# A change to a kernel

A Trainium2 kernel in raw Bass for eight cores. Each change is traced through the code before it is run; then its result is given, and at the end why.

## The inputs

From the reference program:

~~~python
kernel_name = 'mk_vit_tower_d1_tok_img256_r4_ca8fe8'
~~~

The reference program's inputs, by name, type and shape, before any split over the cores:

~~~text
x: float32 [16, 1, 224, 224]
L0_tok_W: float32 [64, 64]
L0_tok_b: float32 [64]
L0_attn_Wk: float32 [64, 64]
L0_attn_Wq: float32 [64, 64]
L0_attn_Wv: float32 [64, 64]
L0_attn_Wlr: float32 [64, 1]
L0_attn_blr: float32 [1]
L0_attn_Ws: float32 [2, 64, 64]
L0_attn_bs: float32 [2, 64]
L0_ffn_ln1_w: float32 [64]
L0_ffn_ln2_w: float32 [64]
L0_ffn_wq: float32 [64, 64]
L0_ffn_wk: float32 [32, 64]
L0_ffn_wv: float32 [32, 64]
L0_ffn_wo: float32 [64, 64]
L0_ffn_router_w: float32 [8, 64]
L0_ffn_w1: float32 [8, 170, 64]
L0_ffn_w2: float32 [8, 64, 170]
L0_ffn_w3: float32 [8, 170, 64]
~~~

## The kernel

This version passes the check below. Parts that the changes do not touch are left out, as marked.

~~~python
from contextlib import ExitStack
import numpy as np
import concourse.bass as bass
from concourse import mybir
F32 = mybir.dt.float32
F32R = mybir.dt.float32r
BF16 = mybir.dt.bfloat16
ALU = mybir.AluOpType
ACT = mybir.ActivationFunctionType
AX = mybir.AxisListType
IMAGES = 16
CORES = 8
OWN = IMAGES // CORES
SIDE = 28
TOK = SIDE * SIDE
TP = 112
NT = TOK // TP
D = 64
PATCH = 8
NH, NKV, HD = 4, 2, 16
# ... lines 21 to 28 left out
HALF = IMAGES * TOK // 2
WIDE = 512
GROUP_W = [WIDE] * (HALF // WIDE) + [HALF % WIDE]
GROUPS = len(GROUP_W)
GROUP_AT = [sum(GROUP_W[:g]) for g in range(GROUPS)]
CHUNK = 128
BANK = 512
# ... lines 36 to 44 left out
C_ID = 0
C_MEAN = C_ID + 128
C_LESS0 = C_MEAN + 128
C_HALF = C_LESS0 + D
# ... lines 49 to 53 left out
C_DEN = C_PAIR + PAIRS * 128
C_FOLD = C_DEN + 128
C_LOW64 = C_FOLD + 64
# ... lines 57 to 59 left out
C_ALL = C_RANK + NT * NE
F_TOK, F_KV, F_W1, F_W1T, F_KT, F_COLS = 0, D, 3 * D, 4 * D, 5 * D, 7 * D
F_BTOK, F_B0, F_B1, F_BLR, F_WLR = range(F_COLS, F_COLS + 5)
F_ALL = F_COLS + 5
def shape_constants():
# ... lines 65 to 67 left out
    for out in range(3):
        for r in range(128):
            part, d = (r % 64) // 16, r % 16
            src = (out * 2 + r // 64) * HD + d
            low = part % 2 if out < 2 else part // 2
            c[src, (C_SELL if low else C_SELH) + out * 128 + r] = 1
# ... lines 74 to 80 left out
    c[:, C_FOLD:C_FOLD + 64] = np.concatenate([np.eye(64), np.eye(64)])
# ... lines 82 to 89 left out
    for f in range(1, D):
        c[f, C_LESS0 + f] = 1
        c[0, C_LESS0 + f] = -1
# ... lines 93 to 99 left out
class Steps:
# ... lines 101 to 104 left out
    def link(self, ins):
        self.n += 1
        ins.then_inc(self.sem, 1)
        self.eng.wait_ge(self.sem, self.base + self.n)
def vit_block(nc, A):
    ctx = ExitStack()
    with ctx:
        def sb(name, shape, dt=F32):
            return ctx.enter_context(nc.sbuf_tensor(name, shape, dt))
        def sem(name):
            return ctx.enter_context(nc.semaphore(name))
        con = sb("con", [128, C_ALL])
# ... lines 117 to 121 left out
        ident = con[:, C_ID:C_ID + 128]
# ... lines 123 to 129 left out
        NV = NKV * HD
        NA = 2 * QK
# ... lines 132 to 139 left out
        wmh = sb("wmh", [128, 2 * PAIRS * PAIR_W], F32R)
        wml = sb("wml", [128, 2 * PAIRS * PAIR_W], F32R)
        w2 = sb("w2", [128, 3 * PAIRS, D])
        wo = sb("wo", [128, D])
        gacc = sb("gacc", [128, 2, D + 1])
# ... lines 145 to 151 stand in the diff
        x1_pair = sb("x1_pair", [TP, NT, OWN, D])
        h_of = [h_all[:, i, :, :] for i in range(OWN)]
        x1_of = [x1_pair[:, :, i, :] for i in range(OWN)]
        each = lambda name, shape, dt=F32: [sb(f"{name}_{i}", shape, dt) for i in range(OWN)]
        rows = [TP, NT, D]
# ... lines 157 to 166 left out
        def first(name, shape):
            return first_room.enter_context(nc.sbuf_tensor(name, shape, F32))
        wide = lambda name: first(name, [128, WIDE])
        fraw = first("fraw", [128, F_ALL])
        w_tok = first("w_tok", [128, 128])[:]
        w_z1, w_kw1, w_kmv, w_w1t, w_turn = [first(n, [128, D])[:] for n in ("w_z1", "w_kw1", "w_kmv", "w_w1t", "w_turn")]
        w_w1 = fraw[:, F_W1:F_W1 + D]
        halves = [slice(a, a + D) for a in (0, D)]
        fmean = first("fmean", [128, 1])
        bias_tok = first("bias_tok", [128, 1])
        half_bias = first("half_bias", [128, 3])
        x1f = first("x1f", [128, HALF])
        eps_ln = first("eps_ln", [128, 1])
        hsq, logv, rs1 = [[wide(f"{n}_{k}") for k in range(2)] for n in ("hsq", "logv", "rs1")]
        error, dz2f, dsum, dz1f = [wide(n) for n in ("error", "dz2f", "dsum", "dz1f")]
        si2, t2, si2m, u2 = [wide(n) for n in ("si2", "t2", "si2m", "u2")]
        alr_rows = first("alr_rows", [128, 2 * HALF // CHUNK])
        si1, u1 = [[wide(f"{n}_{k}") for k in range(2)] for n in ("si1", "u1")]
        t1, si1m = wide("t1"), wide("si1m")
        xs_rows = [first(f"xs_rows{k}", [128, 2 * WIDE // CHUNK, 2 * D]) for k in range(2)]
        dz_rows = first("dz_rows", [128, 2 * WIDE // CHUNK, 2 * D])
        mraw = first("mraw", [128, 2 * PAIRS * PAIR_W])
        own_mid = [first(f"own_mid{i}", rows) for i in range(OWN)]
        own_sq = [first(f"own_sq{i}", rows) for i in range(OWN)]
        first_room.close()
        h2, x2 = each("h2", rows), each("x2", rows)
# ... lines 193 to 195 left out
        sq2 = sb("sq2", rows)
# ... lines 197 to 206 left out
        xc, sg = [early_each(n, rows) for n in ("xc", "sg")]
        sq = sg
        xd = early_each("xd", [TP, NT, 2, D])
        xh, xs, qkh, qkl = [[early(f"{n}_{i}", [r, TOK], F32R) for i in range(OWN)]
                            for n, r in (("xh", 128), ("xs", 128), ("qkh", QK), ("qkl", QK))]
# ... lines 212 to 220 left out
        P = ctx.enter_context(nc.psum_tensor("P", [128, 8, BANK], F32))
        B_DZ, B_Z1, B_KMV, B_Z2, B_DA, B_XS = 0, 2, 3, 4, 5, 6
        GRAD_AT = BANK // 2
# ... lines 224 to 245 left out
        signals = {
# ... lines 247 to 249 left out
            "later_loaded": "each of LATER_LOADS has landed",
            "pool_set": "Pool: one memset done (Pool's own order)",
            "first_set": "Pool: the memsets that the first stage reads are done",
            "set_done": "Pool: the remaining memsets are done",
            "dve_steps": "DVE: one step of a chain of dependent DVE instructions done",
            "bias_ps": "PE: mean of the patch bias",
            "fold_w_ps": "PE: both layers' weights folded with the key projection",
            "less0_ps": "PE: Wk with feature 0's row taken off the others",
            "centre_ready": "DVE: centred patch weights and bias",
            "fw_ready": "DVE: the folded first-pass weights",
            "masks_ready": "DVE: selection, identity and causal mask copies",
            "high_parts": "ACT: high part of weight block n (SPLIT)",
            "weights_split": "DVE: low part of weight block n (SPLIT)",
# ... lines 263 to 289 left out
            "xs_turned": "PE: tokens (odd counts), silu of layer 1 (even counts) turned to rows",
            "xs_saved": "ACT: those rows in SBUF",
            "alr_ready": "ACT: tanh of the learning-rate logits",
            "dz_turned": "PE: a layer's gradient turned to rows",
            "dz_saved": "DVE: those rows times the learning rate",
            "grad_ps": "PE: group g added to the weight gradients",
            "gsum_ready": "DVE: gradient sums in SBUF",
            "gfold_ps": "PE: weight and bias gradients",
            "nws_ready": "DVE: updated weights and biases",
            "wz_ps": "PE: Wq times layer 1's new weights",
            "wz_pair_ready": "DVE: the same, block diagonal for two images",
            "w1_pair_ready": "DVE: layer 2's new weights, block diagonal",
            "query_ps": "PE: queries",
            "recall1_ps": "PE: layer 1's pre-activation",
            "recall_silu1": "ACT: its silu",
            "a1_ready": "DVE: layer 1's output",
            "recall2_ps": "PE: layer 2's pre-activation",
            "recall_silu2": "ACT: its silu",
            "recalled": "DVE: layer 2's output",
            "recalled_ps": "PE: the same turned to token rows",
            "qx_zero": "Pool: rows below the queries zeroed, then the normalised inputs x2",
# ... lines 311 to 313 left out
            "mxt_ps": "PE: a chunk's maxima as rows",
# ... lines 315 to 321 left out
            "den_ps": "PE: each head's sum on all its rows",
# ... lines 323 to 334 left out
            "xmh_ready": "ACT: its high part",
            "xm_ready": "DVE: high | low parts",
# ... lines 337 to 340 left out
            "wt_ps": "PE: the same turned to rows",
            "wth_ready": "ACT: their high part",
            "wts_ready": "DVE: high | low parts",
# ... lines 344 to 347 left out
            "bw_ps": "PE: a pair's routing weights on its rows",
# ... lines 349 to 352 left out
            "fold_ps": "PE: both experts of each pair summed, token rows",
# ... lines 354 to 356 left out
        S = {name: sem(name) for name in signals}
# ... lines 358 to 367 left out
        in_prepare = {
            "xd_ps": "PE: the same turned to features",
            "xh_ready": "ACT: its high part",
            "xs_ready": "DVE: high | low parts",
# ... lines 372 to 374 left out
            "qkh_ready": "ACT: its high part",
            "qkl_ready": "DVE: its low part",
            "v_high": "ACT: a key head's values, product of the high parts",
            "v_saved": "DVE: the values",
            "spread0_ps": "PE: chunk 0 of two heads' rows",
            "spread1_ps": "PE: chunk 1 of two heads' rows",
            "rows0_ready": "chunk 0 of those rows in SBUF",
            "rows1_ready": "chunk 1 of those rows in SBUF",
# ... lines 383 to 395 left out
        XT_BANK = B_DZ
        QUERY_BANK = [B_Z1, B_KMV]
        def spread_rows(eng, copy, i, o, c):
            dst, first, b = kx[i] if o == 2 else qx[i], 0 if o == 2 else 2 * o, spread_bank(i, o) + c
            eng.wait_ge(SP[i][f"spread{c}_ps"], o + 1)
            copy(dst[0:64, first, tok_cols(c)], P[0:64, b, 0:width(c)])
            copy(dst[0:64, first + 1, tok_cols(c)],
                 P[64:128, b, 0:width(c)]).then_inc(SP[i][f"rows{c}_ready"], 1)
        block = ctx.enter_context(nc.Block())
        D_AFTER, D_ROUTER = 2, 23
        SPLIT = [(araw[:, 0:NA], wah[:], wal[:], 0), (araw[:, NA:], wv[:, 0:NV], wv[:, NV:], 0),
                 (rraw[:], wr[:, 0:NB], wr[:, NB:], 1)]
# ... lines 408 to 413 stand in the diff
                       (rraw[0:64, :], A["router"]), (rraw[64:128, :], A["router"]),
                       (lnw[0:64, :], A["lnw"]), (lnw[64:128, :], A["lnw"]),
                       (mraw[0:64], A["w13"]), (mraw[64:128], A["w13"]), (w2[:], A["w2"]), (wo[:], A["wo"]))
        @block.sync
        def _(sp):
# ... lines 419 to 426 left out
            for dst, src in LATER_LOADS:
                sp.dma_start(dst, src).then_inc(S["later_loaded"], 16)
            for i in range(OWN):
                for c, (t0, t1) in enumerate(CHUNKS):
# ... lines 431 to 434 left out
        def _(pool):
# ... lines 436 to 438 left out
            settings = [(wz_pair[:], 0.0), (w1_pair[:], 0.0), (xs_rows[0][:, :, 0:1], 1.0), (xs_rows[1][:, :, 0:1], 1.0), (wt[:], 0.0)]
# ... lines 440 to 449 left out
            half = con[0:TP, C_HALF:C_HALF + NT]
            for i in range(OWN):
                pool.wait_ge(S["own_var"], i + 1)
                stats = st[i]
                nc.gpsimd.tensor_tensor(stats[:, 3, :], stats[:, 2, :], half, ALU.pow).then_inc(S["own_rstd"], 1)
            def rstd(stats, asked, given, count):
                pool.wait_ge(asked, count)
                nc.gpsimd.tensor_tensor(stats[:, 3, :], stats[:, 2, :], half, ALU.pow).then_inc(given, 1)
# ... lines 458 to 462 left out
            def prepare(i):
                if i:
# ... lines 465 to 469 left out
                    for k in range(OWN):
                        scale = st[k][:, 3, :].unsqueeze(2).broadcast_to(rows)
# ... lines 472 to 478 left out
            def scores(i):
                for n, (kb, q0, q1) in enumerate(PIECES):
# ... lines 481 to 501 left out
            def experts(j):
                for n in range(27):
                    if n % 3 == 2 and n > 2:
                        g = n // 3 - 1
                        c, p = g // PAIRS, g % PAIRS
                        w, cols = width(c), tok_cols(c)
# ... lines 508 to 514 left out
                        before = zz[:, 0, 0:w] if p == 1 else zacc[:, cols]
                        ins = nc.gpsimd.tensor_tensor(zacc[:, cols], before, zz[:, g % 2, 0:w], ALU.add)
                        ins.then_inc(S["z_added"], 2 if p == 1 else 1)
# ... lines 518 to 521 left out
        def _(pe):
            mm = nc.tensor.matmul
            def transposes(src, rows, b, ready):
                for c, (t0, t1) in enumerate(CHUNKS):
                    for t in range(t0, t1):
                        last = nc.tensor.transpose(P[0:rows, b + c, (t - t0) * TP:(t - t0 + 1) * TP],
                                                   src(t), ident[0:TP, 0:TP])
                    last.then_inc(ready, 1)
            pe.wait_ge(S["loaded"], 16 * len(FIRST_LOADS))
            pe.wait_ge(S["first_set"], 1)
            mm(P[:, 4, 0:1], con[:, C_MEAN:C_MEAN + 128], fraw[:, F_BTOK:F_BTOK + 1],
               start=True, stop=True).then_inc(S["bias_ps"], 1)
# ... lines 534 to 541 stand in the diff
                last.then_inc(ready, 1)
            def own_tokens(i):
                pe.wait_ge(S["own_in"], 32)
                if OWN_FROM + i >= 2:
                    pe.wait_ge(S["log_ready"], OWN_FROM + i - 1)
                tiled(OWN_BANK[i], lambda t: own[:, i * TOK + t * TP:i * TOK + (t + 1) * TP], tokw[:], S["own_ps"])
            def product(bank, weights, moving, g, first=True, last=True):
                return mm(P[:, bank, 0:GROUP_W[g]], weights, moving, start=first, stop=last)
# ... lines 550 to 556 left out
            def variances(g):
# ... lines 558 to 562 left out
                product(4 + g % 4, con[:, C_MEAN:C_MEAN + 128], hsq[g % 2][:, 0:GROUP_W[g]], g).then_inc(S["var_ps"], 1)
            pe.wait_ge(S["centre_ready"], 1)
            centred(0)
            for g in range(GROUPS):
                if g + 1 < GROUPS:
# ... lines 568 to 573 left out
            def same_half(bank, weights, moving, g, first, last):
                for r in halves:
                    ins = mm(P[r, bank, 0:GROUP_W[g]], weights(r), moving[r, :], start=first, stop=last)
                return ins
            def other_half(bank, weights, moving, g, first, last):
                for k, r in enumerate(halves):
                    ins = mm(P[halves[1 - k], bank, 0:GROUP_W[g]], weights[r, :], moving[r, :], start=first, stop=last)
                return ins
            def to_rows(src, g, banks, at, weights, turned_back):
                for j in range(GROUP_W[g] // CHUNK):
                    for k, r in enumerate(halves):
                        for c in halves:
                            tok = slice(j * CHUNK + c.start, j * CHUNK + c.stop)
                            last = mm(P[c, banks[k], at + j * D:at + (j + 1) * D], src[r, tok], weights(r),
# ... lines 588 to 601 stand in the diff
            pe.wait_ge(S["x1f_ready"], GROUPS - 2)
            other_half(B_Z1, w_z1, x1f[:, cols_of(0)], 0, True, True).then_inc(S["z1_ps"], 1)
            for g in range(GROUPS + 1):
                if g < GROUPS:
                    x, s1 = x1f[:, cols_of(g)], si1[g % 2][:, 0:GROUP_W[g]]
                    if g >= 1:
                        pe.wait_ge(S["curve2"], 3 * g - 1)
                    else:
                        pe.wait_ge(S["log_ready"], GROUPS)
# ... lines 611 to 613 left out
                        pe.wait_ge(S["xt_saved"], 2)
                    if g >= 2:
                        pe.wait_ge(S["dsum_ready"], g - 1)
                if g < GROUPS:
                    other_half(B_Z2, w_kw1, x, g, True, False).then_inc(S["early_ps"], 1)
# ... lines 619 to 643 stand in the diff
                if g + 1 < GROUPS:
                    pe.wait_ge(S["curve1"], 3 * g + 2)
                    other_half(B_Z1, w_z1, x1f[:, cols_of(g + 1)], g + 1, True, True).then_inc(S["z1_ps"], 1)
                if g < GROUPS:
# ... lines 648 to 666 stand in the diff
            pe.wait_ge(S["nws_ready"], 1)
            mm(P[:, 0, 0:D], wq_t[:], nws[0:D, 0, 0:D], start=True, stop=True).then_inc(S["wz_ps"], 1)
            weights_split = S["weights_split"]
            def recall():
                pe.wait_ge(S["wz_pair_ready"], 1)
                for c in range(2):
                    mm(P[:, 4 + c, 0:width(c)], wz_pair[:], xt[:, tok_cols(c)], start=True, stop=True).then_inc(S["recall1_ps"], 1)
                pe.wait_ge(S["w1_pair_ready"], 1)
                for c in range(2):
                    pe.wait_ge(S["a1_ready"], c + 1)
                    mm(P[:, 6 + c, 0:width(c)], w1_pair[:], recall_t[:, tok_cols(c)], start=True,
                       stop=True).then_inc(S["recall2_ps"], 1)
                for c, (t0, t1) in enumerate(CHUNKS):
                    pe.wait_ge(S["recalled"], c + 1)
                    for t in range(t0, t1):
                        last = nc.tensor.transpose(P[0:TP, 4 + c, (t - t0) * 128:(t - t0 + 1) * 128],
                                                   recall_t[:, t * TP:(t + 1) * TP], ident)
# ... lines 684 to 689 left out
            def prepare(i):
# ... lines 691 to 695 left out
                if not i:
                    pe.wait_ge(weights_split, len(SPLIT))
                for c in range(2):
                    pe.wait_ge(S["xs_ready"], c + 1)
                    for k in range(2):
                        for w in (wah, wal):
                            last = mm(P[0:QK, qk_bank(i, c) + k, 0:width(c)], w[:, k * QK:(k + 1) * QK],
                                      xs[i][:, tok_cols(c)], start=(w is wah), stop=(w is wal))
# ... lines 704 to 706 left out
                for t in range(NT):
                    last = mm(P[0:TP, b + 2, t * 2 * NV:(t + 1) * 2 * NV], xs[i][:, t * TP:(t + 1) * TP], wv[:],
# ... lines 709 to 711 left out
                for o in range(3):
                    for c in range(2):
# ... lines 714 to 718 left out
                        if o == 2:
                            pe.wait_ge(S[f"rows{c}_ready"], 1)
                        bank = spread_bank(i, o) + c
                        mm(P[:, bank, 0:width(c)], sel[0:QK, o, :], qkh[i][:, tok_cols(c)], start=True, stop=False)
                        mm(P[:, bank, 0:width(c)], sel[0:QK, 3 + o, :], qkl[i][:, tok_cols(c)], start=False,
                           stop=True).then_inc(S[f"spread{c}_ps"], 1)
                    yield
            def maxima(i):
# ... lines 727 to 731 left out
                for qt in range(NT):
                    for h in range(NH):
                        for k0, k1 in key_chunks(qt):
# ... lines 735 to 739 left out
                            last = mm(flat[0:TP, o + k0:o + k0 + wide], qx[i][:, h, qt * TP:(qt + 1) * TP],
                                      kx[i][:, h // 2, k0:k0 + wide], start=True, stop=diag >= k1)
                            if diag < k1:
                                last = mm(flat[0:TP, o + diag:o + k1], idb[:],
# ... lines 744 to 747 left out
            def shift(i):
                pe.wait_ge(S["max_ready"], i + 1)
                if not i:
                    for c in range(2):
                        pe.wait_ge(SP[1][f"rows{c}_ready"], 3)
                for c, (t0, t1) in enumerate(CHUNKS):
                    for t in range(t0, t1):
                        last = mm(P[64:96, SHIFT_BANK[i] + c, (t - t0) * TP:(t - t0 + 1) * TP], mx[i][:, t, :],
                                  ident[0:TP, 0:TP], start=True, stop=True)
                    last.then_inc(S["mxt_ps"], 1)
                yield
            def scores(i):
                if i:
                    pe.wait_ge(S["exp_done"], 22)
                def weights(n):
                    kb, q0, q1 = PIECES[n]
                    for hp in range(2):
# ... lines 765 to 770 left out
                        for j in range(2):
                            first_q = min(q0, q1 - LEAST)
                            last = mm(P[0:TP, (m % 2) * 2 + j, 0:q1 - first_q], kx[i][:, hp, kb * TP:(kb + 1) * TP],
                                      qx[i][:, 2 * hp + j, first_q:q1], start=True, stop=True)
                        last.then_inc(S["st_ps"], 1)
                def values(n):
# ... lines 777 to 781 left out
                    for h in range(NH):
                        last = mm(P[32 * h:32 * h + 32, 6 + c, q0 - 448 * c:q1 - 448 * c], v1[i][:, kb, h // 2, :],
# ... lines 784 to 827 left out
            def experts(j):
                def up(n):
                    c, p, k = n // 12, n // 3 % 4, n % 3
                    m = TAIL_W if k == 2 else MAIN
                    for b, ready, freed in ((2, "h1_ps", "silu_done"), (4, "h3_ps", "hh_ready")):
# ... lines 833 to 845 left out
                        for w in (wmh, wml):
                            last = mm(P[0:m, b + n % 2, 0:width(c)], w[:, o:o + m], xm[j][:, tok_cols(c)],
                                      start=(w is wmh), stop=(w is wml))
                        last.then_inc(S[ready], 1)
                def down(g):
# ... lines 851 to 857 left out
                    mm(P[:, 7, 0:w], selp[:, p, :], wts[j][:, tok_cols(c)], start=True,
# ... lines 859 to 864 left out
                    for e in range(2):
                        mm(P[64 * e:64 * e + 64, 6, 0:w], w2[:, 3 * p + e, :], hh[:, g % 2, e, 0:w], start=True,
                           stop=False)
                    for e in range(2):
                        last = mm(P[64 * e:64 * e + 64, 6, 0:w], w2[64 * e:64 * e + TAIL, 3 * p + 2, :],
# ... lines 870 to 877 left out
            def finish(j):
                for c, (t0, t1) in enumerate(CHUNKS):
# ... lines 880 to 885 left out
                    for t in range(t0, t1):
                        last = mm(fold_out(end, c, t - t0), zacc[:, t * TP:(t + 1) * TP],
                                  con[:, C_FOLD:C_FOLD + 64], start=True, stop=not end)
                    if end:
                        pe.wait_ge(S["z_ready"], 8 * OWN)
                        for t in range(t1 - t0):
                            last = mm(fold_out(end, c, t), zz[:, 1, t * TP:(t + 1) * TP],
                                      con[:, C_FOLD:C_FOLD + 64], start=False, stop=True)
# ... lines 894 to 897 left out
        def _(act):
            copy = lambda out, in_: nc.scalar.activation(out, in_, ACT.Copy)
            def evacuate(dst, rows, b, ps, ready, i, per, n, S=S):
                for c in range(2):
                    act.wait_ge(S[ps], i * per + n + c)
                    copy(dst[0:rows, tok_cols(c)], P[0:rows, b + c, 0:width(c)]).then_inc(S[ready], 1)
# ... lines 904 to 907 left out
            def curve(dst, bank, func, bias, scale, w):
                return nc.scalar.activation(dst[:, 0:w], P[:, bank, 0:w], func, bias=bias, scale=scale)
            def row_tiles(at, w):
                return P[:, B_XS:B_XS + 2, at:at + w // 2].rearrange("p h (j f) -> p h j f", f=D)
            def rows_saved(dst, first, at, w, n, skip=0):
                act.wait_ge(S["xs_turned"], n)
                m = w // CHUNK
                rows = dst[:, 0:2 * m, first + skip:first + D].rearrange("p (h j) f -> p h j f", h=2)
                copy(rows, row_tiles(at, w)[:, :, :, skip:]).then_inc(S["xs_saved"], 1)
            def squares(g):
                act.wait_ge(S["hc_ps"], g + 1)
                curve(hsq[g % 2], g % 4, ACT.Square, bias_tok[:], 1.0, GROUP_W[g]).then_inc(S["hsq_ready"], 1)
            def high_part(n):
                raw, high, low, ln = SPLIT[n]
                if n == 0:
                    act.wait_ge(S["later_loaded"], 16 * len(LATER_LOADS))
                nc.scalar.activation(high, raw, ACT.Copy, scale=lnw[:, ln:ln + 1]).then_inc(S["high_parts"], 1)
            act.wait_ge(S["centre_ready"], 1)
            b_0, b_1 = fraw[:, F_B0:F_B0 + 1], fraw[:, F_B1:F_B1 + 1]
            squares(0)
            for g in range(GROUPS):
                w = GROUP_W[g]
                if g + 1 < GROUPS:
# ... lines 931 to 934 left out
                curve(logv[g % 2], 4 + g % 4, ACT.Ln, eps_ln[:], 1.0, w).then_inc(S["log_ready"], 1)
# ... lines 936 to 940 left out
            def layer1(g):
                w, k = GROUP_W[g], g % 2
                act.wait_ge(S["z1_ps"], g + 1)
                curve(si1[k], B_Z1, ACT.Silu, b_0, 1.0, w).then_inc(S["curve1"], 1)
                if g >= 1:
                    act.wait_ge(S["slope1"], g)
                curve(t1, B_Z1, ACT.Tanh, half_bias[:, 0:1], 0.5, w).then_inc(S["curve1"], 1)
                act.wait_ge(S["curve1"], 3 * g + 1)
                nc.scalar.activation(si1m[:, 0:w], si1[k][:, 0:w], ACT.Copy, bias=-1.0).then_inc(S["curve1"], 1)
# ... lines 950 to 974 stand in the diff
                        act.wait_ge(S[given], c + 1)
                        nc.scalar.activation(silu_t[:, tok_cols(c)], P[:, bank + c, 0:width(c)], ACT.Silu,
                                             bias=nws[:, layer, D:D + 1]).then_inc(S[done], 1)
                yield
            def memory(i):
# ... lines 980 to 1009 left out
            def shift(i):
                act.wait_ge(S["mxt_ps"], 2 * i + 1)
                for h in range(NH):
                    nc.scalar.activation(qx[i][64:96, h, tok_cols(0)], P[64:96, SHIFT_BANK[i], 0:width(0)], ACT.Copy,
                                         scale=con[64:96, C_MAXROW + h:C_MAXROW + h + 1]
                                         ).then_inc(S["mrow_act"], 1)
                yield
            def scores(i):
                for n, (kb, q0, q1) in enumerate(PIECES):
# ... lines 1019 to 1036 left out
            def after(i):
                for c in range(2):
                    cols = tok_cols(c)
                    act.wait_ge(S["den_ps"], 2 * i + c + 1)
                    nc.scalar.activation(yn[:, cols], P[:, DEN_BANK[i] + c, 0:width(c)], ACT.Ln).then_inc(S["den_log"], 1)
                    act.wait_ge(S["den_log"], 2 * i + c + 1)
                    nc.scalar.activation(yn[:, cols], yn[:, cols], ACT.Exp, scale=-1.0).then_inc(S["rden_ready"], 1)
# ... lines 1044 to 1057 left out
            def experts(j):
                for n in range(26):
                    if n < 24:
# ... lines 1061 to 1065 left out
                        nc.scalar.activation(su[0:r, n % 2, 0:w], P[0:r, 2 + n % 2, 0:w],
                                             ACT.Silu).then_inc(S["silu_done"], 1)
# ... lines 1068 to 1077 left out
        def _(dve):
# ... lines 1079 to 1083 left out
            def variance(src, centre, var, link, st, sq, xc=None):
                if centre:
                    link(V.reduce_sum(st[:, 0, :], src, axis=AX.X))
                    link(V.scalar_tensor_tensor(xc, over_tiles(st[:, 0, :]), -1.0 / D, src, ALU.mult, ALU.add))
# ... lines 1088 to 1090 left out
                V.tensor_scalar(st[:, 2, :], st[:, 5, :], 1.0 / D, EPS_LN if centre else EPS_RMS, ALU.mult,
                                ALU.add).then_inc(var, 1)
            dve.wait_ge(S["loaded"], 16 * len(FIRST_LOADS))
            dve.wait_ge(S["first_set"], 1)
            link(V.reduce_sum(fmean[:], fraw[:, F_TOK:F_TOK + D], axis=AX.X))
            link(V.tensor_scalar(fmean[:], fmean[:], -1.0 / D, None, ALU.mult))
            for r in halves:
                V.tensor_scalar(w_tok[r, r], fraw[r, F_TOK:F_TOK + D], fmean[r, :], None, ALU.add)
            dve.wait_ge(S["bias_ps"], 1)
            V.tensor_tensor(bias_tok[:], fraw[:, F_BTOK:F_BTOK + 1], P[:, 4, 0:1], ALU.subtract).then_inc(S["centre_ready"], 1)
            dve.wait_ge(S["fold_w_ps"], 1)
            V.tensor_copy(w_z1, P[:, 5, 0:D])
# ... lines 1103 to 1109 stand in the diff
            V.tensor_copy(w_turn[:, 0:1], fraw[:, F_WLR:F_WLR + 1])
            V.tensor_tensor(w_kmv, fraw[:, F_KV:F_KV + D], fraw[:, F_KV + D:F_KV + 2 * D], ALU.subtract)
            V.tensor_scalar(w_w1t, fraw[:, F_W1T:F_W1T + D], -0.5, None, ALU.mult)
            V.tensor_scalar(half_bias[:], fraw[:, F_B0:F_B0 + 3], 0.5, None, ALU.mult)
            for half in range(2):
                V.tensor_copy(wk_less0[D:2 * D, half * D:(half + 1) * D], con[D:2 * D, C_ID + D:C_ID + 2 * D])
            def low_part(n):
                raw, high, low, ln = SPLIT[n]
                dve.wait_ge(S["high_parts"], n + 1)
                V.scalar_tensor_tensor(low, raw, lnw[:, ln:ln + 1], high.bitcast(F32), ALU.mult,
                                       ALU.subtract).then_inc(S["weights_split"], 1)
            for g in range(GROUPS):
# ... lines 1122 to 1126 left out
                V.scalar_tensor_tensor(x1f[:, cols_of(g)], P[:, g % 4, 0:GROUP_W[g]], bias_tok[:],
                                       rs1[g % 2][:, 0:GROUP_W[g]], ALU.add, ALU.mult).then_inc(S["x1f_ready"], 1)
# ... lines 1129 to 1131 left out
            dve.wait_ge(S["later_loaded"], 16 * len(LATER_LOADS))
            dve.wait_ge(S["set_done"], 1)
            V.tensor_copy(sel[:], con[:, C_SELH:C_SELH + 768].rearrange("p (o r) -> p o r", o=6))
            V.tensor_copy(selp[:], con[0:40, C_PAIR:C_PAIR + PAIRS * 128].rearrange("p (o r) -> p o r", o=PAIRS))
            V.tensor_copy(idb[:], con[0:TP, C_ID:C_ID + TP])
            V.tensor_copy(maskb[:], con[0:TP, C_MASK:C_MASK + TP]).then_inc(S["masks_ready"], 1)
            def before_first(g):
                w = GROUP_W[g]
                dve.wait_ge(S["da_ps"], g + 1)
                V.tensor_tensor(dsum[:, 0:w], P[:, B_DA, 0:w], error[:, 0:w], ALU.add).then_inc(S["dsum_ready"], 1)
                dve.wait_ge(S["slope1"], g + 1)
                dve.wait_ge(S["dsum_ready"], g + 1)
                V.scalar_tensor_tensor(dz1f[:, 0:w], u1[g % 2][:, 0:w], -2.0, dsum[:, 0:w], ALU.add,
                                       ALU.mult).then_inc(S["dz1_ready"], 1)
            def slope1(g):
                w, k = GROUP_W[g], g % 2
                dve.wait_ge(S["curve1"], 3 * g + 3)
                V.scalar_tensor_tensor(u1[k][:, 0:w], t1[:, 0:w], -1.0, si1m[:, 0:w], ALU.add,
                                       ALU.mult).then_inc(S["slope1"], 1)
            def add_gradient(g):
                dve.wait_ge(S["grad_ps"], g + 1)
                src = P[:, B_DZ:B_DZ + 2, GRAD_AT:GRAD_AT + 2 * D]
                if g:
                    dve.wait_ge(S["grad_added"], g)
                    ins = V.tensor_tensor(gparts[:], gparts[:], src, ALU.add)
                else:
                    ins = V.tensor_copy(gparts[:], src)
                ins.then_inc(S["grad_added"], 1)
            def weighted_rows(g, first, n):
                dve.wait_ge(S["dz_turned"], n)
                dve.wait_ge(S["alr_ready"], g + 1)
                if g >= 1:
                    dve.wait_ge(S["grad_ps"], g)
                w, t = GROUP_W[g], 2 * GROUP_AT[g] // CHUNK
                m = w // CHUNK
                src = P[:, B_DZ:B_DZ + 2, 0:w // 2].rearrange("p h (j f) -> p h j f", f=D)
# ... lines 1168 to 1185 stand in the diff
                dve.wait_ge(S["slope2"], g + 1)
                dve.wait_ge(S["kmv_used"], g + 1)
                V.scalar_tensor_tensor(dz2f[:, 0:w], u2[:, 0:w], -2.0, error[:, 0:w], ALU.add,
# ... lines 1189 to 1207 stand in the diff
            link(V.scalar_tensor_tensor(gtmp[:], gacc[:], -1.0, gacc[:], ALU.mult, ALU.max))
            link(V.tensor_scalar(gtmp[:], gtmp[:], EPS_ADAM, None, ALU.add))
            link(V.reciprocal(gtmp[:], gtmp[:]))
            link(V.scalar_tensor_tensor(gtmp[:], gacc[:], LR, gtmp[:], ALU.mult, ALU.mult))
            V.tensor_tensor(nws[:], nws[:], gtmp[:], ALU.subtract).then_inc(S["nws_ready"], 1)
            dve.wait_ge(S["wz_ps"], 1)
            for r in halves:
                last = V.tensor_copy(wz_pair[r, r], P[r, 0, 0:D])
            last.then_inc(S["wz_pair_ready"], 1)
            dve.wait_ge(S["nws_ready"], 1)
# ... lines 1218 to 1223 stand in the diff
                                stats[:, at, :].unsqueeze(2).unsqueeze(3).broadcast_to([TP, NT, 2, D]),
                                ALU.mult).then_inc(ready, 1)
            def low_parts(dst, high, low, b, given, ready, i, S=S):
                r = dst.shape[0]
                for c in range(2):
                    dve.wait_ge(S[given], 2 * i + c + 1)
                    V.scalar_tensor_tensor(dst[:, tok_cols(c)], high[:, tok_cols(c)].bitcast(F32),
                                           con[0:r, low:low + 1], P[0:r, b + c, 0:width(c)], ALU.mult,
                                           ALU.add).then_inc(S[ready], 1)
# ... lines 1233 to 1235 left out
            router = Steps(dve, S["route_steps"])
            def recall():
                for c in range(2):
                    cols = tok_cols(c)
                    dve.wait_ge(S["query_ps"], c + 1)
# ... lines 1241 to 1246 stand in the diff
                    V.tensor_tensor(recall_t[:, cols], recall_t[:, cols], silu_t[:, cols], ALU.add).then_inc(S["recalled"], 1)
                yield
            def memory(i):
                S, link, stats = SM[i], pre[i].link, st[i]
                for c, (t0, t1) in enumerate(CHUNKS):
                    dve.wait_ge(recalled_ps, c + 1)
                    answer = P[0:TP, 4 + c, 0:(t1 - t0) * 128].rearrange("p (t k f) -> p t k f", k=OWN, f=D)[:, :, i, :]
                    link(V.tensor_tensor(h2[i][:, t0:t1, :], h_of[i][:, t0:t1, :], answer, ALU.add))
                link(V.reduce_sum(stats[:, 0, :], h2[i][:], axis=AX.X))
                V.scalar_tensor_tensor(xc[i][:], over_tiles(stats[:, 0, :]), -1.0 / D, h2[i][:], ALU.mult, ALU.add).then_inc(S["xc_ready"], 1)
# ... lines 1257 to 1259 left out
                V.tensor_scalar(stats[:, 1, :], stats[:, 5, :], 1.0 / D, EPS_LN, ALU.mult, ALU.add)
                V.tensor_scalar(stats[:, 2, :], stats[:, 5, :], (1.0 + EPS_RMS) / D, EPS_RMS * EPS_LN, ALU.mult,
                                ALU.add).then_inc(S["var_pre"], 1)
# ... lines 1263 to 1266 left out
            def prepare(i):
                low_parts(xs[i], xh[i], C_LOW64, 4 * i, "xh_ready", "xs_ready", 0, SP[i])
                yield
                for c in range(2):
                    cols, b = tok_cols(c), qk_bank(i, c)
                    dve.wait_ge(SP[i]["qk_ps"], c + 1)
                    V.tensor_tensor(qk[i][:, cols], P[0:QK, b, 0:width(c)], rope[:, 0, cols], ALU.mult)
                    V.tensor_tensor(qk_sin[i][:, cols], P[0:QK, b + 1, 0:width(c)], rope[:, 1, cols],
                                    ALU.mult).then_inc(SP[i]["rope_read"], 1)
                    dve.wait_ge(SP[i]["rope_read"], c + 1)
                    V.tensor_tensor(qk[i][:, cols], qk[i][:, cols], qk_sin[i][:, cols], ALU.add).then_inc(SP[i]["rope_done"], 1)
                    yield
                for c in range(2):
                    cols = tok_cols(c)
                    dve.wait_ge(SP[i]["qkh_ready"], c + 1)
                    V.tensor_tensor(qkl[i][:, cols], qk[i][:, cols], qkh[i][:, cols].bitcast(F32),
# ... lines 1283 to 1286 left out
                for g in range(NKV):
                    last = V.tensor_tensor(v1[i][:, :, g, 0:HD], v1[i][:, :, g, 0:HD], v[:, :, 1, g, :], ALU.add)
# ... lines 1289 to 1310 left out
            def shift(i):
                dve.wait_ge(S["mxt_ps"], 2 * i + 2)
                for h in range(NH):
                    V.tensor_scalar(qx[i][64:96, h, tok_cols(1)], P[64:96, SHIFT_BANK[i] + 1, 0:width(1)],
                                    con[64:96, C_MAXROW + h:C_MAXROW + h + 1], None,
                                    ALU.mult).then_inc(S["mrow_dve"], 1)
                yield
            rank = con[0:TP, C_RANK:C_RANK + NT * NE].rearrange("p (t e) -> p t e", e=NE)
            def after(i):
# ... lines 1320 to 1328 left out
                V.tensor_tensor(x2[i][:], x2[i][:], tiles(b), ALU.add).then_inc(S["wo_used"], 1)
# ... lines 1330 to 1332 left out
                V.tensor_tensor(h2[i][:], h2[i][:], x2[i][:], ALU.add).then_inc(S["rest_ready"], 1)
# ... lines 1334 to 1338 left out
            def route(i):
# ... lines 1340 to 1346 left out
                link(V.tensor_tensor(rs(2), rs(2), lg[:, :, 1, :], ALU.add))
# ... lines 1348 to 1403 left out
            def finish(j):
                for c, (t0, t1) in enumerate(CHUNKS):
# ... lines 1406 to 1408 left out
                    V.tensor_tensor(x2[j][:, t0:t1, :], h2[j][:, t0:t1, :], folded, ALU.add).then_inc(S["out_ready"], 1)
                    yield
            second_pass(recall, memory, prepare, maxima, shift, scores, after, route, spread, experts, finish)
LOAD_FROM = [0, 1, 3, 6, 9, GROUPS]
# ... lines 1413 to 1419 left out
def load_columns(k):
    first, end = LOAD_FROM[k], LOAD_FROM[k + 1]
# ... lines 1422 to 1429 left out
def lay_out(x, L0_tok_W, L0_tok_b, L0_attn_Wk, L0_attn_Wq, L0_attn_Wv, L0_attn_Wlr, L0_attn_blr, L0_attn_Ws,
# ... lines 1431 to 1434 left out
    halves = np.concatenate([patches[:, :HALF], patches[:, HALF:]], 0)
# ... lines 1436 to 1443 left out
    half = HD // 2
# ... lines 1445 to 1462 left out
    con, rope = shape_constants()
# ... lines 1464 to 1488 left out
~~~

## The check

Each version is built for the chip and then run in the instruction-level simulator with its race detector on. The run must end, and the outputs must be finite and agree with the reference within bounds. A version can fail by a data race, a semaphore race, a deadlock, NaN or inf, wrong values, a read of memory that it has not written, or a refusal by the build. The simulator fills memory that was never written with NaN and refuses most reads of bytes that still belong to an earlier tile.

## Change 1, to the kernel above

~~~diff
--- before.py
+++ after.py
@@ -145,7 +145,7 @@
         gtmp = sb("gtmp", [128, 2, D + 1])
         gsum = sb("gsum", [128, 2 * D])
         gparts = sb("gparts", [128, 2, 2 * D])
-        wk_less0 = sb("wk_less0", [128, 2 * D])
+        wk_less0, wk_twice = [sb(n, [128, 2 * D]) for n in ("wk_less0", "wk_twice")]
         own = sb("own", [128, OWN * TOK])
         xt = sb("xt", [128, TOK])
         h_all = sb("h_all", [TP, OWN, NT, D])
@@ -408,6 +408,7 @@
         for k in range(2 * PAIRS):
             part = slice(k * PAIR_W, (k + 1) * PAIR_W)
             SPLIT.append((mraw[:, part], wmh[:, part], wml[:, part], 1))
+        SPLIT_EARLY = 3
         FIRST_LOADS = ((fraw[:], A["fw"]), (con[:, 0:C_FIRST], A["con"][:, 0:C_FIRST]), (ws[:], A["ws"]))
         LATER_LOADS = ((con[:, C_FIRST:], A["con"][:, C_FIRST:]), (rope[:], A["rope"]), (wq_t[:], A["wq_t"]), (wq_pair[:], A["wq"]),
                        (araw[0:64, :], A["attnw"]), (araw[64:128, :], A["attnw"]),
@@ -534,8 +535,9 @@
             for l in range(2):
                 last = mm(P[:, 5, l * D:(l + 1) * D], fraw[0:D, F_KT:F_KT + 2 * D], ws[0:D, l, 0:D], start=True, stop=True)
             last.then_inc(S["fold_w_ps"], 1)
-            mm(P[0:D, 6, 0:D], con[0:D, C_LESS0:C_LESS0 + D], fraw[0:D, F_KV:F_KV + D],
-               start=True, stop=True).then_inc(S["less0_ps"], 1)
+            for r in halves:
+                last = mm(P[r, 6, 0:D], con[0:D, C_LESS0:C_LESS0 + D], fraw[0:D, F_KV:F_KV + D], start=True, stop=True)
+            last.then_inc(S["less0_ps"], 1)
             def tiled(b, lhs, rhs, ready):
                 for t in range(NT):
                     last = mm(P[0:TP, b, t * D:(t + 1) * D], lhs(t), rhs, start=True, stop=True)
@@ -588,14 +590,23 @@
                                       start=True, stop=True)
                 last.then_inc(S[turned_back], 1)
             def gradient(g):
+                n = 2 * GROUP_W[g] // CHUNK
+                xs = xs_rows[g % 2]
+                def add(t, out, rows, cols, layer, first, last):
+                    for k, r in enumerate(halves):
+                        ins = mm(P[out, B_DZ + 1 - k, GRAD_AT + cols.start:GRAD_AT + cols.stop], xs[r, t, rows],
+                                 dz_rows[r, t, layer], start=first, stop=last)
+                    return ins
+                low, high = halves
+                pe.wait_ge(S["xs_saved"], 2 * g + 2)
+                pe.wait_ge(S["dz_saved"], 2 * g + 1)
+                for t in range(n):
+                    add(t, low, low, high, high, t == 0, t + 1 == n)
+                    add(t, high, high, high, high, t == 0, t + 1 == n)
                 pe.wait_ge(S["dz_saved"], 2 * g + 2)
-                pe.wait_ge(S["xs_saved"], 2 * g + 2)
-                n = 2 * GROUP_W[g] // CHUNK
-                for t in range(n):
-                    for c in halves:
-                        for k, r in enumerate(halves):
-                            last = mm(P[c, B_DZ + 1 - k, GRAD_AT:GRAD_AT + 2 * D], xs_rows[g % 2][r, t, c],
-                                      dz_rows[r, t, :], start=t == 0, stop=t == n - 1)
+                for t in range(0, n, 2):
+                    add(t, low, low, low, low, False, t + 2 == n)
+                    last = add(t + 1, high, low, low, low, False, t + 2 == n)
                 last.then_inc(S["grad_ps"], 1)
             own_half = lambda r: ident[r, r]
             pe.wait_ge(S["set_done"], 1)
@@ -619,25 +630,23 @@
                 if g >= 1:
                     same_half(B_DA, lambda r: w_w1t[r, :], dz2f[:, 0:GROUP_W[g - 1]], g - 1, True,
                               True).then_inc(S["da_ps"], 1)
-                    if g >= 2:
-                        pe.wait_ge(S["grad_added"], g - 1)
-                    to_rows(dz2f, g - 1, (B_DZ + 1, B_DZ), 0, own_half, "dz_turned")
                 if g < GROUPS:
-                    if g == 0:
+                    if g >= 1:
+                        pe.wait_ge(S["xs_saved"], 2 * g)
+                    else:
                         pe.wait_ge(S["x1f_ready"], GROUPS)
-                    else:
+                    to_rows(x, g, (B_XS, B_XS + 1), 0, lambda r: w_turn[r, :], "xs_turned")
+                if g < GROUPS:
+                    if g >= 1:
                         pe.wait_ge(S["kmv_used"], g)
                     pe.wait_ge(S["curve1"], 3 * g + 1)
                     other_half(B_KMV, w_kmv, x, g, True, False).then_inc(S["early_ps"], 1)
                     pe.wait_ge(S["early_ps"], 2 * g + 1)
                     same_half(B_Z2, lambda r: w_w1[r, :], s1, g, False, True).then_inc(S["z2_ps"], 1)
-                    if g >= 1:
-                        pe.wait_ge(S["xs_saved"], 2 * g)
-                    to_rows(x, g, (B_XS, B_XS + 1), 0, lambda r: w_turn[r, :], "xs_turned")
                 if g >= 1:
-                    pe.wait_ge(S["dz1_ready"], g)
-                    pe.wait_ge(S["dz_saved"], 2 * g - 1)
-                    to_rows(dz1f, g - 1, (B_DZ + 1, B_DZ), 0, own_half, "dz_turned")
+                    if g >= 2:
+                        pe.wait_ge(S["grad_added"], g - 1)
+                    to_rows(dz2f, g - 1, (B_DZ + 1, B_DZ), 0, own_half, "dz_turned")
                 if g == 0:
                     pe.wait_ge(S["own_ready"], OWN)
                     transposes(lambda t: x1_pair[:, t, :, :].rearrange("p i f -> p (i f)"), 128, XT_BANK, S["xt_ps"])
@@ -648,19 +657,22 @@
                     pe.wait_ge(S["early_ps"], 2 * g + 2)
                     same_half(B_KMV, own_half, s1, g, False, True).then_inc(S["kmv_ps"], 1)
                 if g >= 1:
-                    gradient(g - 1)
+                    pe.wait_ge(S["dz1_ready"], g)
+                    pe.wait_ge(S["dz_saved"], 2 * g - 1)
+                    to_rows(dz1f, g - 1, (B_DZ + 1, B_DZ), 0, own_half, "dz_turned")
                 if g < GROUPS:
                     pe.wait_ge(S["xs_saved"], 2 * g + 1)
                     to_rows(si1[g % 2], g, (B_XS + 1, B_XS), GRAD_AT, own_half, "xs_turned")
+                if g >= 1:
+                    gradient(g - 1)
             pe.wait_ge(S["gsum_ready"], 1)
-            mm(P[:, B_DA, 0:D], wk_less0[0:D, :], gsum[0:D, 0:D], start=True, stop=True)
+            pe.wait_ge(S["later_loaded"], 16 * len(LATER_LOADS))
+            mm(P[:, B_DA, 0:D], wk_twice[:], gsum[:, 0:D], start=True, stop=True)
             mm(P[:, B_DA + 1, 0:D], wk_less0[:], gsum[:, D:2 * D], start=True, stop=True)
-            for l in range(2):
-                for half in range(2):
-                    last = mm(P[half * D:(half + 1) * D, B_DZ, l:l + 1], gsum[0:1, l * D:(l + 1) * D], ident[0:1, 0:1],
-                              start=True, stop=True)
+            for l, row0 in enumerate((con[:, C_FOLD:C_FOLD + 1], ident[:, 0:1])):
+                for r in halves:
+                    last = mm(P[r, B_DZ, l:l + 1], gsum[:, l * D:(l + 1) * D], row0, start=True, stop=True)
             last.then_inc(S["gfold_ps"], 1)
-            pe.wait_ge(S["later_loaded"], 16 * len(LATER_LOADS))
             for c in range(2):
                 mm(P[:, QUERY_BANK[c], 0:width(c)], wq_pair[:], xt[:, tok_cols(c)], start=True,
                    stop=True).then_inc(S["query_ps"], 1)
@@ -950,25 +962,27 @@
             layer1(0)
             for g in range(GROUPS):
                 w, k = GROUP_W[g], g % 2
-                act.wait_ge(S["z2_ps"], g + 1)
-                curve(si2, B_Z2, ACT.Silu, b_1, 1.0, w).then_inc(S["curve2"], 1)
-                curve(t2, B_Z2, ACT.Tanh, half_bias[:, 1:2], 0.5, w).then_inc(S["curve2"], 1)
-                act.wait_ge(S["curve2"], 3 * g + 1)
-                nc.scalar.activation(si2m[:, 0:w], si2[:, 0:w], ACT.Copy, bias=-1.0).then_inc(S["curve2"], 1)
                 act.wait_ge(S["xs_turned"], 2 * g + 1)
                 t, m = 2 * GROUP_AT[g] // CHUNK, w // CHUNK
                 rates = alr_rows[:, t:t + 2 * m].rearrange("p (h j) -> p h j", h=2)
                 nc.scalar.activation(rates, row_tiles(0, w)[:, :, :, 0], ACT.Tanh, bias=half_bias[:, 2:3],
                                      scale=0.5).then_inc(S["alr_ready"], 1)
                 rows_saved(xs_rows[k], 0, 0, w, 2 * g + 1, skip=1)
-                if 1 <= g <= len(SPLIT):
-                    high_part(g - 1)
+                act.wait_ge(S["z2_ps"], g + 1)
+                curve(si2, B_Z2, ACT.Silu, b_1, 1.0, w).then_inc(S["curve2"], 1)
+                curve(t2, B_Z2, ACT.Tanh, half_bias[:, 1:2], 0.5, w).then_inc(S["curve2"], 1)
+                act.wait_ge(S["curve2"], 3 * g + 1)
+                nc.scalar.activation(si2m[:, 0:w], si2[:, 0:w], ACT.Copy, bias=-1.0).then_inc(S["curve2"], 1)
                 if g == 0:
                     act.wait_ge(S["xt_ps"], 1)
                     copy(xt[:, tok_cols(0)], P[:, XT_BANK, 0:width(0)]).then_inc(S["xt_saved"], 1)
                 if g + 1 < GROUPS:
                     layer1(g + 1)
                 rows_saved(xs_rows[k], D, GRAD_AT, w, 2 * g + 2)
+                if 1 <= g <= SPLIT_EARLY:
+                    high_part(g - 1)
+            for n in range(SPLIT_EARLY, len(SPLIT)):
+                high_part(n)
             def recall():
                 for layer, (bank, given, done) in enumerate(((4, "recall1_ps", "recall_silu1"), (6, "recall2_ps", "recall_silu2"))):
                     for c in range(2):
@@ -1103,7 +1117,8 @@
             V.tensor_copy(w_kw1, P[:, 5, D:2 * D])
             dve.wait_ge(S["less0_ps"], 1)
             for half in range(2):
-                last = V.tensor_copy(wk_less0[0:D, half * D:(half + 1) * D], P[0:D, 6, 0:D])
+                V.tensor_copy(wk_less0[0:D, half * D:(half + 1) * D], P[0:D, 6, 0:D])
+                last = V.tensor_copy(wk_twice[:, half * D:(half + 1) * D], P[:, 6, 0:D])
             last.then_inc(S["fw_ready"], 1)
             for n, r in enumerate(halves):
                 V.tensor_copy(w_turn[r, 1:], con[r, C_ID + n * D + 1:C_ID + (n + 1) * D])
@@ -1168,18 +1183,17 @@
                 rates = alr_rows[:, t:t + 2 * m].rearrange("p (h j) -> p h j", h=2).unsqueeze(3).broadcast_to([128, 2, m, D])
                 dst = dz_rows[:, 0:2 * m, first:first + D].rearrange("p (h j) f -> p h j f", h=2)
                 V.scalar_tensor_tensor(dst, rates, 1.0, src, ALU.add, ALU.mult).then_inc(S["dz_saved"], 1)
+            slope1(0)
             for g in range(GROUPS):
                 w, k = GROUP_W[g], g % 2
                 if g >= 1:
                     before_first(g - 1)
                     weighted_rows(g - 1, D, 2 * g - 1)
-                    slope1(g)
-                    weighted_rows(g - 1, 0, 2 * g)
-                else:
-                    slope1(g)
                 dve.wait_ge(S["kmv_ps"], g + 1)
                 dve.wait_ge(S["curve2"], 3 * g + 1)
                 V.tensor_tensor(error[:, 0:w], P[:, B_KMV, 0:w], si2[:, 0:w], ALU.add).then_inc(S["kmv_used"], 1)
+                if g >= 1:
+                    weighted_rows(g - 1, 0, 2 * g)
                 dve.wait_ge(S["curve2"], 3 * g + 3)
                 V.scalar_tensor_tensor(u2[:, 0:w], t2[:, 0:w], -1.0, si2m[:, 0:w], ALU.add,
                                        ALU.mult).then_inc(S["slope2"], 1)
@@ -1189,19 +1203,24 @@
                                        ALU.mult).then_inc(S["dz2_ready"], 1)
                 if g >= 1:
                     add_gradient(g - 1)
+                if g + 1 < GROUPS:
+                    slope1(g + 1)
                 if g == 0:
                     dve.wait_ge(S["xt_ps"], 2)
                     V.tensor_copy(xt[:, tok_cols(1)], P[:, XT_BANK + 1, 0:width(1)]).then_inc(S["xt_saved"], 1)
-                if 1 <= g <= len(SPLIT):
+                if 1 <= g <= SPLIT_EARLY:
                     low_part(g - 1)
             before_first(GROUPS - 1)
             weighted_rows(GROUPS - 1, D, 2 * GROUPS - 1)
             weighted_rows(GROUPS - 1, 0, 2 * GROUPS)
             link(V.tensor_scalar(nws[:], ws[:], 1.0 - LR * WD, None, ALU.mult))
             dve.wait_ge(S["grad_ps"], GROUPS)
+            low_part(SPLIT_EARLY)
             add_gradient(GROUPS - 1)
             dve.wait_ge(S["grad_added"], GROUPS)
             V.tensor_tensor(gsum[:], gparts[:, 0, :], gparts[:, 1, :], ALU.add).then_inc(S["gsum_ready"], 1)
+            low_part(SPLIT_EARLY + 1)
+            low_part(SPLIT_EARLY + 2)
             dve.wait_ge(S["gfold_ps"], 1)
             link(V.tensor_scalar(gacc[:, :, 0:D], P[:, B_DA:B_DA + 2, 0:D], -MAX_ALR / (2 * D), None, ALU.mult))
             link(V.tensor_scalar(gacc[:, :, D], P[:, B_DZ, 0:2], -MAX_ALR / (2 * D), None, ALU.mult))
@@ -1218,6 +1237,8 @@
             for r in halves:
                 last = V.tensor_copy(w1_pair[r, r], nws[r, 1, 0:D])
             last.then_inc(S["w1_pair_ready"], 1)
+            low_part(SPLIT_EARLY + 3)
+            low_part(SPLIT_EARLY + 4)
             rs = lambda k: rt[:, k, :, :]
             def twice(dup, src, stats, ready, at=3):
                 V.tensor_tensor(dup[:], src.unsqueeze(2).broadcast_to([TP, NT, 2, D]),
@@ -1241,6 +1262,8 @@
                     dve.wait_ge(S["recall_silu1"], c + 1)
                     V.tensor_tensor(recall_t[:, cols], silu_t[:, cols], P[:, QUERY_BANK[c], 0:width(c)],
                                     ALU.add).then_inc(S["a1_ready"], 1)
+                for n in range(SPLIT_EARLY + 5, len(SPLIT)):
+                    low_part(n)
                 for c in range(2):
                     cols = tok_cols(c)
                     dve.wait_ge(S["recall_silu2"], c + 1)
~~~

### Trace

1. Hunks in order.
   - SBUF: `wk_twice` [128, 128] fp32 is added, 512 B per partition.
   - `SPLIT_EARLY = 3`.
   - PE `less0`: bank 6 is filled on both partition halves.
   - PE `gradient`: it waits `xs_saved` 2g+2 and `dz_saved` 2g+1, does the high columns, then waits `dz_saved` 2g+2 and does the low columns, in banks 0 and 1 from column 256.
   - PE loop: x rows move first, dz2 rows go after z2, and `gradient(g - 1)` goes last.
   - PE fold: `wk_twice`, `row0` operands, `later_loaded` earlier.
   - ACT loop: rates and x rows move ahead of z2, and high parts from 3 on go after the loop.
   - DVE: `wk_twice` copies, `slope1` one group ahead, dz1 rows after `error`, low parts spread out to `recall`.

2. Sizes. HALF is 16*784/2 = 6272, so there are 12 groups of 512 and one of 128, and GROUPS = 13. Row tiles n = 8 for groups 0 to 11 and 2 for group 12. `n//3 % 4` in `experts` gives PAIRS = 4, so `SPLIT` has 11 entries.

3. `less0` and `wk_twice`. `mm(P[r, 6, 0:D], con[0:D, ...], fraw[0:D, ...])` has K on partitions 0-63 and output at 0 or 64, a combination `other_half` also uses. Both halves of bank 6 are written, and the `less0_ps` increment is on the second matmul. Matmuls complete in program order, so the DVE read of `P[:, 6, 0:D]` sees both. All 128 rows and columns of `wk_twice` are written before `fw_ready`.

4. Is the regrouped gradient arithmetic right? dz2 goes to `dz_rows` columns D:2D (first=D, count 2g-1) and dz1 to 0:D. High columns: low rows get x times dz2 (row 0 is the ones column), high rows get silu times dz2. Low columns: even t lands on low rows and odd t on high rows, both x times dz1. `wk_twice[:]` against `gsum[:, 0:D]` adds the two halves. `C_FOLD` column 0 is 1 at rows 0 and 64, giving layer 1's bias; `ident[:, 0:1]` picks row 0 for layer 2. The values are right, and `later_loaded` is waited before the fold constant is read.

5. The low columns never use start=True. Are their bits clear? For t = 0 the high-column matmuls with start=True hit banks 1 and 0, on low then high partitions. The Trainium skill's PSUM page says such a matmul clears the bits of the whole bank on the quadrants written, so all four bank-half pairs are clear at columns 256-319. The first low-column matmul overwrites and later ones add. With n = 2, t = 0 and t + 1 = 1 cover both halves. No start follows inside the group. As far as the bits go, closed.

6. Who else uses banks 0 and 1 during `gradient`? PE in iteration g: `to_rows(dz1f, g - 1, (B_DZ + 1, B_DZ), 0, ...)` increments `dz_turned` to 2g. DVE then runs `weighted_rows(g - 1, 0, 2 * g)`, reading `P[:, B_DZ:B_DZ + 2, 0:w // 2]`, all partitions of banks 0 and 1, and increments `dz_saved` to 2g. PE meanwhile reaches `gradient(g - 1)`, whose first waits are `xs_saved` 2g and `dz_saved` 2g-1. Value 2g-1 comes from the dz2 rows, and PE has already waited for it before turning dz1. So neither wait covers the dz1 read. PE then writes `P[out, B_DZ + 1 - k, 320:384]`.

7. Does another wait close it? Middle trip g = 5: between dz1's turn and the gradient stands `pe.wait_ge(S["xs_saved"], 11)`, an ACT increment for x rows. ACT's printed path to 11 waits `xs_turned` 11, nothing from `dz_saved` 10. `xs_saved` 10 is older still. First trip g = 1: `xs_saved` 3 and 2, `dz_saved` 1; the dz1 read gives `dz_saved` 2. Nothing orders them. The old gradient waited for `dz_saved` 2g+2 in its own index before its first write, which covered this read; the new one takes that wait only before the low columns.

8. Last trip g = 13: the g < GROUPS blocks are skipped, so PE goes straight from `to_rows(dz1f, 12, ...)` to `gradient(12)` with `xs_saved` 26 and `dz_saved` 25. DVE has `weighted_rows(12, 0, 26)` next after its dz2 rows, and wakes on `dz_turned` 26. PE starts writing bank 1 while DVE reads banks 1 and 0. If ACT has already saved silu rows 26, only semaphore latency separates them.

9. Are disjoint columns enough? DVE reads 0-255 at most, PE writes 320-383. The PSUM page says a TensorE write and a VectorE access in one bank and quadrant collide even on disjoint columns, with an error and wrong data. Quadrants are the same too: DVE reads all 128 partitions. The kernel's own neighbour shows the need: `to_rows(si1...)` at GRAD_AT waits for `xs_saved` 2g+1 although its columns differ from those ACT reads. This is an unclosed bank conflict.

10. Deadlock? DVE iteration g ends with `slope1(g + 1)`, needing `curve1` 3g+6. ACT's `layer1(g + 1)` needs `z1_ps` g+2 (PE iteration g, before the gradient) and `slope1` g+1 (DVE iteration g-1). `add_gradient(g - 1)` needs `grad_ps` g, which needs `dz_saved` 2g (earlier on DVE) and `xs_saved` 2g+1 (early in ACT iteration g). PE's x rows need `xs_saved` 2g, from ACT's previous iteration. No cycle.

11. Reuse of buffers. `dz2f` is rewritten after `kmv_ps` g+1, which PE completes after turning dz2 of g-1. `xs_rows[g % 2]` is rewritten after `xs_turned` 2g+1, issued behind `gradient(g - 2)`. `t1` is held by `slope1` g+1 in ACT. `u1[(g + 1) % 2]` was last read earlier on DVE, by `before_first(g - 1)`, whose `dz1_ready` feeds PE's gradient and so precedes the `grad_ps` g that DVE waits for.

12. Split parts: high 0-2 early, 3-10 after the loop; low 0-2, then 3, 4-5, 6-7, 8-10. All 11 are counted before PE's `weights_split` wait. `mraw` sits in `first_room`, whose bytes are reused, and is now read as late as `recall`; the later allocations are partly left out, so nothing is concluded there.

13. Weighing: values, written-bits and waits for progress hold. The missing order between PE's high-column gradient writes and DVE's dz1 row read in banks 0 and 1 exists in every group and is tightest in the last. A PSUM bank conflict is the expected first failure. The residual doubt is whether the detector judges by bank or by bytes.

Verdict before the run: it fails with a data race (chance of passing: 17 in 100).

### Result

The version failed with a data race.

~~~text
PsumBankConflict: PSUM bank conflict (core 0): PE WRITE(P) and the earlier DVE READ(P) both use PSUM bank 1, partitions 0-31, and nothing orders them: the earlier instruction is DVE instruction #59 and engine PE is only synchronized with DVE instructions through #57.
Prior Instruction I-4054 : DVE TensorScalarPtr wait:S[alr_ready]>=1 out=[dt.float32@dz_rows_set:[[1024, 128], [128, 8], [1, 64]]] in=[dt.float32@alr_rows_set:[[98, 128], [1, 8], [0, 64]], 1, dt.float32@P_set:[[4096, 128], [512, 2], [1, 256]]] op0=AluOpType.add reverse0=False op1=AluOpType.mult reverse1=False apply_transpose=False is_tensor_scalar_addr=False is_scalar_tensor_tensor=True is_tensor_tensor_scan=False negate_second_output=False  update:S[dz_saved]++1
Current Instruction I-473 :  PE Matmult wait:S[dz_saved]>=1 out=[dt.float32@P_set+832:[[4096, 64], [1, 64]]] in=[dt.float32@dz_rows_set+64:[[1024, 64], [1, 64]], dt.float32@xs_rows0_set:[[1024, 64], [1, 64]]] start_tensor_calc=True stop_tensor_calc=False tile_size=(64, 64) tile_position=(0, 0) 
~~~

## Why change 1 failed

Another version passed the same check. Against the failing version:

~~~diff
--- before.py
+++ after.py
@@ -599,14 +599,13 @@
                     return ins
                 low, high = halves
                 pe.wait_ge(S["xs_saved"], 2 * g + 2)
-                pe.wait_ge(S["dz_saved"], 2 * g + 1)
+                pe.wait_ge(S["dz_saved"], 2 * g + 2)
                 for t in range(n):
                     add(t, low, low, high, high, t == 0, t + 1 == n)
                     add(t, high, high, high, high, t == 0, t + 1 == n)
-                pe.wait_ge(S["dz_saved"], 2 * g + 2)
                 for t in range(0, n, 2):
-                    add(t, low, low, low, low, False, t + 2 == n)
-                    last = add(t + 1, high, low, low, low, False, t + 2 == n)
+                    add(t, low, low, low, low, t == 0, t + 2 == n)
+                    last = add(t + 1, high, low, low, low, t == 0, t + 2 == n)
                 last.then_inc(S["grad_ps"], 1)
             own_half = lambda r: ident[r, r]
             pe.wait_ge(S["set_done"], 1)
~~~

In PE iteration g = 1, `to_rows(dz1f, g - 1, (B_DZ + 1, B_DZ), 0, ...)` raises `dz_turned` to 2. DVE then runs `weighted_rows(g - 1, 0, 2 * g)`. This is I-4054: it reads `P` banks 0 and 1, columns 0-255, and raises `dz_saved` to 2.

PE goes on to `gradient(0)`, whose wait before the high columns is `pe.wait_ge(S["dz_saved"], 2 * g + 1)`, the value 1. The dz2 rows already gave that value. The matmul I-473 writes at `P_set+832` = 512 + 320, bank 1, column 320. Its wait says nothing about the dz1 read, and `xs_saved` is counted by ACT.

The repair makes the first wait `2 * g + 2`, so every gradient write follows both row reads. That cures the order. The kernel before the change had the same wait ahead of its first matmul. The added `t == 0` starts have no part in that order: they clear bits, not data, after the high-column sums are complete.

The deciding rule is in the Trainium skill's PSUM page and in the message: two engines conflict by bank and quadrant, even on disjoint columns. On a chip an overlap would raise `PSUM_COLLISION`, and the DVE read could return wrong rows. How often the two overlap was not run.

The trace in hindsight. Step 6 decided it, with step 7 ruling out the other waits and step 9 supplying the bank rule. The message confirms both: PE waits `dz_saved` 1, DVE's read gives 2, and the write falls in bank 1 at column 320. It also settles the doubt in step 13, since the checker judges by bank and not by bytes.

"tightest in the last" was not run, and the message names group 0. Step 12 left the `mraw` reuse open because of left-out lines. The passing version keeps those late reads and the same loop order, so in the simulator neither that reuse nor the progress traced in step 10 fails.

To carry over. When an accumulation is split so that part of it starts on a lower semaphore count, check that this count still covers every other engine's read of the same PSUM banks, disjoint columns included, and not only the operands of the first part.
